# A change to a kernel

A Trainium2 kernel in Tile for eight cores. Each change is traced through the code before it is run; then its result is given, and at the end why.

## The inputs

From the reference program:

~~~python
kernel_name = 'mk_decoder_preln_d1_seqx_r4_e0352e'
~~~

The reference program's inputs, by name, type and shape, before any split over the cores:

~~~text
x: bfloat16 [4, 512, 256]
ctx_1024: bfloat16 [4, 1601, 256]
L0_attn_Wq: bfloat16 [256, 1024]
L0_attn_Wk: bfloat16 [256, 1024]
L0_attn_Wv: bfloat16 [256, 1024]
L0_attn_Wo: bfloat16 [1024, 256]
L0_attn_bo: bfloat16 [256]
L0_attn_rel_pos_bias: bfloat16 [16, 256]
L0_xattn_Wq: bfloat16 [256, 256]
L0_xattn_bq: bfloat16 [256]
L0_xattn_Wkv: bfloat16 [512, 256]
L0_xattn_bkv: bfloat16 [512]
L0_xattn_q_gamma: bfloat16 [16]
L0_xattn_k_gamma: bfloat16 [16]
L0_ffn_classifier_weight: bfloat16 [40, 256]
L0_ffn_e_score_correction_bias: bfloat16 [40]
L0_ffn_gate_up_proj: bfloat16 [40, 256, 256]
L0_ffn_down_proj: bfloat16 [32, 256, 128]
~~~

## The kernel

This version passes the check below.

~~~python
from concourse import mybir
import concourse.bass as bass
from contextlib import ExitStack
F = mybir.dt.float32
B = mybir.dt.bfloat16
I32 = mybir.dt.int32
AF = mybir.ActivationFunctionType
OP = mybir.AluOpType
AX = mybir.AxisListType.X
PSUM = bass.MemoryType.PSUM
DRAM = bass.MemoryType.DRAM
RMS_EPS = 1.1920928955078125e-07
def input_shard_spec():
    b = (("core_a", "core_b"), None, None)
    return {"x": b, "ctx_1024": b}
def kernel(tc, ins, outs):
    with ExitStack() as es:
        _body(tc, tc.nc, {k: v[:] for k, v in ins.items()}, outs, es)
def _body(tc, nc, ins, outs, es):
    def pool(name, bufs, stack=es, **k):
        return stack.enter_context(tc.tile_pool(name=name, bufs=bufs, **k))
    cst = pool("cst", 1)
    wk = pool("wk", 1)
    pt = pool("pt", 1)
    psX = {n: pool("ps" + n, 1, space=PSUM) for n in ("xa", "xb", "gA", "gB")}
    psW = pool("psW", 1, space=PSUM)
    psA = pool("psA", 1, space=PSUM)
    drm = pool("drm", 1, space=DRAM)
    early_es = ExitStack()
    ear = pool("ear", 1, stack=early_es)
    V, S, G, T = nc.vector, nc.scalar, nc.gpsimd, nc.tensor
    def ap(t, off, dims):
        a = t[:]
        return bass.AP(a.tensor, a.offset + off, dims)
    x = ins["x"][0]
    xnv = x.rearrange("(c k p) d -> c p k d", p=128, k=2)
    xov = x.rearrange("(c p two) d -> two p c d", p=128, two=2)
    xkt = [ear.tile([128, 2, 256], B, name=f"xkt{c}") for c in range(2)]
    xo = cst.tile([128, 2, 256], B, name="xo")
    rpb = ear.tile([16, 256], B, name="rpb")
    w3 = {n: ear.tile([128, 2, 1024], B, name="w" + n) for n in ("Wk", "Wq", "Wv")}
    ctxT = ear.tile([128, 2, 1664], B, name="ctxT")
    WkvT = ear.tile([128, 2, 512], B, name="WkvT")
    WqxT = cst.tile([128, 2, 256], B, name="WqxT")
    WcT = cst.tile([128, 2, 64], B, name="WcT")
    WcT2 = cst.tile([128, 2, 16], B, name="WcT2")
    WgT = [cst.tile([128, 2, 2048], B, name=f"WgT{i}") for i in range(4)]
    WdT = [cst.tile([128, 1, 2048], B, name=f"WdT{i}") for i in range(4)]
    ctx = ins["ctx_1024"][0]
    TR = nc.sync.dma_start_transpose
    E_ = mybir.EngineType
    es.enter_context(tc.manual_schedule(engines={E_.SP}))
    ms = ExitStack()
    ms.enter_context(tc.manual_schedule())
    S.preload_act_table_set("natural_log_exp_and_others")
    nc.sync.dma_start(out=rpb[:], in_=ins["L0_attn_rel_pos_bias"])
    nc.sync.dma_start(out=xkt[0][:], in_=xnv[0])
    nc.sync.dma_start(out=xkt[1][:], in_=xnv[1])
    def ldw(n):
        nc.sync.dma_start(out=w3[n][:], in_=ins["L0_attn_" + n].rearrange("(c p) n -> p c n", p=128))
    ldw("Wk")
    ldw("Wq")
    warm = cst.tile([128, 512], B, name="warm")
    V.memset(warm[:], 0.0)
    wps = psA.tile([128, 512], F, name="a")
    for _ in range(9):
        T.matmul(wps[:], lhsT=warm[:, 0:128], rhs=warm[:], start=True, stop=True)
    hg = nc.gpsimd.partition_id() % 2
    pm = ear.tile([128, 3, 64], B, name="pm")
    flip = ear.tile([128, 128], B, name="flip")
    ident = cst.tile([128, 128], B, name="ident")
    G.memset(pm[:], 0.0)
    for k, base in enumerate((-126, -127, -126)):
        G.affine_select(out=pm[:, k], in_=pm[:, k], compare_op=OP.not_equal, fill=1.0, base=base, pattern=[[2, 64]], channel_multiplier=1)
    G.tensor_copy(flip[:], pm[:].rearrange("p a b -> p (a b)")[:, bass.ds(hg * 64, 128)])
    def bcast(name, src, n, p=None):
        t = (p or cst).tile([128, n], B, name=name)
        G.dma_start(out=t[:], in_=src.partition_broadcast(128))
        return t
    E = ear.tile([16, 256], B, name="E")
    S.activation(E[:], rpb[:], AF.Exp, scale=1.0 / 64)
    TB0 = ear.tile([16, 384], B, name="TB0")
    TB1 = ear.tile([16, 386], B, name="TB1")
    ps_ = E[:].ap[0][0]
    V.memset(TB0[:, 0:128], 0.0)
    V.memset(TB1[:, 0:129], 0.0)
    V.tensor_copy(TB0[:, 128:256], ap(E, 255, [[ps_, 16], [-2, 128]]))
    V.tensor_copy(TB0[:, 256:384], E[:, 0:1].to_broadcast([16, 128]))
    V.tensor_copy(TB1[:, 129:257], ap(E, 254, [[ps_, 16], [-2, 128]]))
    V.tensor_copy(TB1[:, 257:386], E[:, 0:1].to_broadcast([16, 129]))
    tbl = drm.tile([16, 2, 384], B, name="tbl")
    G.dma_start(out=tbl[:, 0, :], in_=TB0[:])
    G.dma_start(out=tbl[:, 1, :], in_=TB1[:, bass.ds(hg, 384)])
    G.dma_start(out=w3["Wv"][:], in_=ins["L0_attn_Wv"].rearrange("(c p) n -> p c n", p=128))
    EBT = ear.tile([128, 16, 320], B, name="EBT")
    nc.sync.dma_start(out=EBT[0:64], in_=ap(tbl, 1, [[1, 64], [768, 16], [1, 320]]))
    nc.sync.dma_start(out=EBT[64:128], in_=ap(tbl, 384 + 1, [[1, 64], [768, 16], [1, 320]]))
    bkv = bcast("bkv", ins["L0_xattn_bkv"], 512)
    G.memset(ident[:], 1.0)
    G.affine_select(out=ident[:], in_=ident[:], compare_op=OP.is_equal, fill=0.0, base=0, pattern=[[-1, 128]], channel_multiplier=1)
    TR(out=WkvT[:], in_=ins["L0_xattn_Wkv"])
    TR(out=ctxT[:, :, 0:512], in_=ctx[0:512, :])
    Wo = ear.tile([128, 8, 256], B, name="Wo")
    nc.sync.dma_start(out=Wo[:], in_=ins["L0_attn_Wo"].rearrange("(c p) n -> p c n", p=128))
    TR(out=ctxT[:, :, 512:1024], in_=ctx[512:1024, :])
    TR(out=WqxT[:], in_=ins["L0_xattn_Wq"])
    TR(out=ctxT[:, :, 1024:1600], in_=ctx[1024:1600, :])
    VV = ear.tile([128, 4, 16, 65], B, name="VV")
    G.memset(VV[:, :, :, 64:65], 1.0)
    kbs = [ear.tile([128, 2, 16, 32], B, name=f"kb{i}") for i in range(3)]
    KxT = cst.tile([128, 13, 4, 128], B, name="KxT")
    Vx = cst.tile([128, 13, 16, 17], B, name="Vx")
    qbs = [cst.tile([128, 16, 32], B, name=f"qb{c}") for c in range(2)]
    bkview = bkv[:].rearrange("p (a two) -> p two a", two=2)
    eps5 = cst.tile([128, 1], F, name="eps5")
    epsr = cst.tile([128, 1], F, name="epsr")
    V.memset(eps5[:], 1e-5)
    V.memset(epsr[:], RMS_EPS)
    QB = [cst.tile([128, 4, 4, 128], B, name=f"QB{c}") for c in range(2)]
    nm_ = {}
    xbs = []
    def mems():
        for k in range(3):
            G.memset(kbs[k][:].bitcast(F), 0.0)
        G.dma_start(out=xo[:], in_=xov[bass.ds(hg, 1), :, :, :].rearrange("o p c d -> (o p) c d"))
        bo = nm_["bo"] = bcast("bo", ins["L0_attn_bo"], 256)
        nm_["bqx"] = bcast("bqx", ins["L0_xattn_bq"], 256)
        gq = bcast("gq", ins["L0_xattn_q_gamma"], 16)
        gk = bcast("gk", ins["L0_xattn_k_gamma"], 16)
        for c in range(2):
            G.memset(qbs[c][:].bitcast(F), 0.0)
        for c in range(2):
            G.memset(QB[c][:].bitcast(F), 0.0)
        G.memset(Vx[:, :, :, 16:17], 1.0)
        with nc.allow_non_contiguous_dma(reason="one row"):
            G.dma_start(out=ctxT[:, :, 1600:1601], in_=ctx[1600:1601, :].rearrange("o (c p) -> p c o", p=128))
        nm_["esb"] = bcast("esb", ins["L0_ffn_e_score_correction_bias"], 40)
        for c in range(2):
            xb = cst.tile([128, 256], F, name=f"xb{c}")
            G.tensor_tensor(xb[:], xo[:, c, :], bo[:], OP.add)
            xbs.append(xb)
        gqk = nm_["gqk"] = cst.tile([128, 16], F, name="gqk")
        G.tensor_tensor(gqk[:], gq[:], gk[:], OP.mult)
        G.tensor_scalar(gqk[:], gqk[:], 0.25, None, OP.mult)
    def rsqrt_act(out, var, n, scale, eps, np_=128):
        t = wk.tile([128, n], F, name=f"lnv{n}", bufs=2)
        S.activation(t[0:np_], var, AF.Ln, scale=scale, bias=eps[0:np_])
        S.activation(out, t[0:np_], AF.Exp, scale=-0.5)
    def rsqrt_dve(out, var, eps):
        ve = wk.tile([128, 1], F, name="ve")
        xh = wk.tile([128, 1], F, name="xh")
        t = wk.tile([128, 1], F, name="nt")
        V.tensor_scalar(ve[:], var, eps, None, OP.add)
        V.tensor_scalar(out.bitcast(I32), ve[:].bitcast(I32), -0.5, 1597463007.0, OP.mult, OP.add)
        V.tensor_scalar(xh[:], ve[:], -0.5, None, OP.mult)
        for _ in range(2):
            V.tensor_scalar(t[:], out, out, xh[:], OP.mult, OP.mult)
            V.scalar_tensor_tensor(out, t[:], 1.5, out, op0=OP.add, op1=OP.mult)
    def ln_gen(srcs, dsts, act=True):
        n = len(srcs)
        mv = wk.tile([128, n, 2], F, name=f"mv{n}", bufs=2)
        rs = wk.tile([128, n], F, name=f"rs{n}", bufs=2)
        for i, s in enumerate(srcs):
            st = wk.tile([128, 6], F, name="bst", bufs=2)
            V.bn_stats(st[:], s)
            V.bn_aggr(mv[:, i, :], st[:])
        yield
        if act:
            rsqrt_act(rs[:], mv[:, :, 1], n, 1.0, eps5)
        else:
            rsqrt_dve(rs[:], mv[:, 0, 1:2], 1e-5)
        for i, (s, d) in enumerate(zip(srcs, dsts)):
            V.tensor_scalar(d, s, mv[:, i, 0:1], rs[:, i:i + 1], OP.subtract, OP.mult)
    def ln(srcs, dsts, act=True):
        for _ in ln_gen(srcs, dsts, act):
            pass
    xT = ear.tile([128, 2, 512], B, name="xT")
    KT = ear.tile([128, 8, 512], B, name="KT")
    QT = ear.tile([128, 8, 256], B, name="QT")
    x1 = [cst.tile([128, 256], F, name=f"x1_{c}") for c in range(2)]
    x2 = [cst.tile([128, 256], F, name=f"x2_{c}") for c in range(2)]
    xps = xT[:].ap[0][0]
    ebs = EBT[:].ap[0][0]
    rot = [0]
    def big(dtype=F, shape=(128, 1024), tag=None):
        if tag is None:
            tag = ("xa", "xb")[rot[0] % 2]
            rot[0] += 1
        if tag == "w":
            return psW.tile(list(shape), dtype, name="w")
        return psX[tag].tile(list(shape), dtype, name="s" + tag)
    grot = [0]
    def gtag():
        grot[0] += 1
        return ("gA", "gB")[grot[0] % 2]
    def ev2(dst, src):
        n = dst.shape[1] // 2
        V.tensor_copy(dst[:, 0:n], src[:, 0:n])
        S.copy(dst[:, n:], src[:, n:])
    def lnT(c):
        xn = [wk.tile([128, 256], B, name=f"xn{i}") for i in range(2)]
        ln([xkt[c][:, i, :] for i in range(2)], [t[:] for t in xn])
        p = psA.tile([128, 2, 256], B, name="a")
        for d in range(2):
            for i in range(2):
                T.transpose(p[:, d, i * 128:(i + 1) * 128], xn[i][:, d * 128:(d + 1) * 128], flip[:])
        V.tensor_copy(xT[:, :, c * 256:(c + 1) * 256], p[:])
    def kproj(c, j0, n, tag, cp):
        p = big(F, (128, n, 256), tag)
        for j in range(n):
            for d in range(2):
                T.matmul(p[:, j, :], lhsT=w3["Wk"][:, d, (j0 + j) * 128:(j0 + j + 1) * 128], rhs=xT[:, d, c * 256:(c + 1) * 256], start=d == 0, stop=d == 1)
        cp(KT[:, j0:j0 + n, c * 256:(c + 1) * 256], p[:])
    def qproj(c, j0, n, tag, cp):
        p = big(F, (128, n, 128), tag)
        for j in range(n):
            for d in range(2):
                rhs = ap(xT, d * 512 + c * 256 + 63, [[xps, 128], [128, 2], [-1, 64]])
                T.matmul(p[:, j, :], lhsT=w3["Wq"][:, d, (j0 + j) * 128:(j0 + j + 1) * 128], rhs=rhs, start=d == 0, stop=d == 1)
        cp(QT[:, j0:j0 + n, c * 128:(c + 1) * 128], p[:])
    def vproj(kt, j0, n, tag, cp):
        p = big(F, (128, n, 512), tag)
        for j in range(n):
            for d in range(2):
                T.matmul(p[:, j, :], lhsT=xT[:, d, kt * 128:(kt + 1) * 128], rhs=w3["Wv"][:, d, (j0 + j) * 512:(j0 + j + 1) * 512], start=d == 0, stop=d == 1)
        cp(VV[:, kt, 8 * j0:8 * (j0 + n), 0:64], p[:].rearrange("p t (a b) -> p (t a) b", b=64))
    def selfattn(c):
        nk = 2 * c + 2
        ppu = 2 // (c + 1)
        O = wk.tile([128, 16, 64], B, name="O", bufs=2)
        box = [None]
        def spv(u, P2):
            for j in range(ppu):
                for b in range(2):
                    hd = 2 * (u * ppu + j) + b
                    if c == 1 and b == 0:
                        box[0] = psW.tile([128, 2, 65], F, name="w")
                    if c == 0 and hd % 4 == 0:
                        box[0] = (psA if c == 0 and hd % 8 == 4 else psW).tile([128, 4, 65], F, name="a" if c == 0 and hd % 8 == 4 else "w")
                    acc = box[0]
                    na = 4 if c == 0 else 2
                    for kr in range(nk):
                        T.matmul(acc[:, hd % na, :], lhsT=P2[:, b, j, kr, :], rhs=VV[:, nk - 1 - kr, hd, :], start=(hd % na == 0 and kr == 0), stop=(kr == nk - 1), skip_group_check=True)
                    if hd % na == na - 1:
                        r = wk.tile([128, na], F, name=f"r{na}", bufs=2)
                        V.reciprocal(r[:], acc[:, :, 64])
                        V.tensor_tensor(O[:, hd - na + 1:hd + 1, :], acc[:, :, 0:64], r[:].unsqueeze(2).to_broadcast([128, na, 64]), OP.mult)
        P2s = {}
        def S_(u):
            if c == 0:
                s0 = big(F, (128, 2, ppu, nk, 128))
                sv = [s0[:, 0], s0[:, 1]]
            else:
                tt = [big(F, (128, ppu, nk, 128), t) for t in ("gA", "gB")]
                sv = [t[:] for t in tt]
            for j in range(ppu):
                hp = u * ppu + j
                for kr in range(nk):
                    kt = nk - 1 - kr
                    for b in range(2):
                        T.matmul(sv[b][:, j, kr, :], lhsT=KT[64 * b:64 * b + 64, hp, kt * 128:(kt + 1) * 128], rhs=QT[64 * b:64 * b + 64, hp, c * 128:(c + 1) * 128], start=True, stop=True)
            def later():
                P = pt.tile([128, 2, ppu, nk, 128], B, name="P", bufs=5)
                P2 = pt.tile([128, 2, ppu, nk, 128], B, name="P2", bufs=5)
                if c == 0:
                    S.activation(P[:], s0[:], AF.Exp, scale=1.0 / 64)
                for b in range(2):
                    if c:
                        S.activation(P[:, b], sv[b], AF.Exp, scale=1.0 / 64)
                    h0 = 2 * u * ppu + b
                    eb = ap(EBT, h0 * 320, [[ebs, 128], [640, ppu], [64, nk], [1, 128]])
                    V.tensor_tensor(P2[:, b], P[:, b], eb, OP.mult)
                P2s[u] = P2
            return later
        def PV_(u):
            spv(u, P2s.pop(u))
        def OT_():
            OT = wk.tile([128, 8, 128], B, name="OT")
            of = O[:].rearrange("p a b -> p (a b)")
            p = psW.tile([128, 8, 128], B, name="w")
            for i in range(8):
                T.transpose(p[:, i, :], of[:, i * 128:(i + 1) * 128], ident[:])
            V.tensor_copy(OT[:], p[:])
            box[0] = OT
        def Wo_():
            y = psW.tile([128, 256], F, name="w")
            for i in range(8):
                T.matmul(y[:], lhsT=box[0][:, i, :], rhs=Wo[:, i, :], start=i == 0, stop=i == 7)
            V.tensor_tensor(x1[c][:], y[:], xbs[c][:], OP.add)
        return S_, PV_, OT_, Wo_
    def ctxkv(k0, act, tags):
        n = 2 if k0 < 12 else 1
        m = 128 if k0 < 12 else 65
        kn = wk.tile([128, 2, 256], B, name="kn", bufs=3)
        sq = wk.tile([128, 2, 256], B, name="sq", bufs=2)
        ss = wk.tile([128, 32], F, name="ss", bufs=2)
        rr = wk.tile([128, 32], F, name="rr", bufs=2)
        def part(i):
            kt = k0 + i
            p = big(F, (128, 512), tags[i])
            for d in range(2):
                T.matmul(p[0:m, :], lhsT=ctxT[:, d, kt * 128:kt * 128 + m], rhs=WkvT[:, d, :], start=d == 0, stop=d == 1)
            pv = p[0:m].rearrange("p (a two) -> p two a", two=2)
            V.tensor_tensor(kn[0:m, i], pv[:, 0], bkview[0:m, 0], OP.add)
            (S.copy if act else V.tensor_copy)(Vx[0:m, kt, :, 0:16], pv[:, 1].rearrange("p (a b) -> p a b", b=16))
            if i < n - 1:
                return None
            if act:
                S.activation(sq[0:m, 0:n], kn[0:m, 0:n], AF.Square)
            else:
                V.tensor_tensor(sq[0:m, 0:n], kn[0:m, 0:n], kn[0:m, 0:n], OP.mult)
            V.tensor_reduce(ss[0:m, 0:n * 16], sq[0:m, 0:n].rearrange("p n (a b) -> p (n a) b", b=16), axis=AX, op=OP.add)
            kb = kbs[k0 // 2 % 3]
            def later():
                rsqrt_act(rr[0:m, 0:n * 16], ss[0:m, 0:n * 16], n * 16, 1.0 / 16, epsr, m)
                G.tensor_tensor(kb[0:m, 0:n, :, 0:16].rearrange("p n a b -> p (n a) b"), kn[0:m, 0:n].rearrange("p n (a b) -> p (n a) b", b=16), rr[0:m, 0:n * 16].unsqueeze(2).to_broadcast([m, n * 16, 16]), OP.mult)
                TR(out=KxT[:, k0:k0 + n].rearrange("p k g b -> p (k g) b"), in_=kb[:, 0:n].rearrange("p k a b -> p (k a b)"))
            return later
        return part
    def ctxnow(k0):
        f = ctxkv(k0, True, (gtag(), gtag()))
        f(0)
        f(1)()
    def qprep(c):
        xn = wk.tile([128, 256], B, name="xnq", bufs=2)
        yield from ln_gen([x1[c][:]], [xn[:]])
        yield
        p = psW.tile([128, 2, 128], B, name="w")
        for d in range(2):
            T.transpose(p[:, d, :], xn[:, d * 128:(d + 1) * 128], ident[:])
        xnT = wk.tile([128, 2, 128], B, name="xnT", bufs=2)
        V.tensor_copy(xnT[:], p[:])
        yield
        pq = psW.tile([128, 256], F, name="w")
        for d in range(2):
            T.matmul(pq[:], lhsT=xnT[:, d, :], rhs=WqxT[:, d, :], start=d == 0, stop=d == 1)
        q = wk.tile([128, 16, 16], F, name="q")
        V.tensor_tensor(q[:].rearrange("p a b -> p (a b)"), pq[:], nm_["bqx"][:], OP.add)
        sq = wk.tile([128, 16, 16], F, name="qsq")
        V.tensor_tensor(sq[:], q[:], q[:], OP.mult)
        ss = wk.tile([128, 16], F, name="qss")
        V.tensor_reduce(ss[:], sq[:], axis=AX, op=OP.add)
        rr = wk.tile([128, 16], F, name="qrr")
        qg = wk.tile([128, 16, 16], F, name="qg")
        G.tensor_tensor(qg[:], q[:], nm_["gqk"][:].unsqueeze(1).to_broadcast([128, 16, 16]), OP.mult)
        yield
        rsqrt_act(rr[:], ss[:], 16, 1.0 / 16, epsr)
        V.tensor_tensor(qbs[c][:, :, 0:16], qg[:], rr[:].unsqueeze(2).to_broadcast([128, 16, 16]), OP.mult)
        yield
        qbf = qbs[c][:].rearrange("p a b -> p (a b)")
        pT = psW.tile([128, 4, 128], B, name="w")
        for d in range(4):
            T.transpose(pT[:, d, :], qbf[:, d * 128:(d + 1) * 128], ident[:])
        for j in range(4):
            V.tensor_copy(QB[c][32 * j:32 * j + 32, :, j, :], pT[32 * j:32 * j + 32])
        G.tensor_tensor(x1[c][:], x1[c][:], bkview[:, 1], OP.add)
        yield
    units = [(q, g) for q in range(3) for g in range(4)] + [(3, 0)]
    def scores(c, quad, g, hs, tiled=False):
        m = 65 if quad == 3 else 128
        ts = [big(F, (128, 2, 4, 128), ("xa", "xb")[h]) for h in hs]
        if tiled:
            for i in range(4):
                for j in range(4):
                    kt, gg = (12, i) if quad == 3 else (4 * quad + i, g)
                    T.matmul(ts[j // 2][0:m, j % 2, i, :], lhsT=KxT[32 * j:32 * j + 32, kt, gg, 0:m], rhs=QB[c][32 * j:32 * j + 32, gg, j, :], start=True, stop=True)
        else:
            for h, t in zip(hs, ts):
                for i in range(2):
                    kt, gg = (12, 2 * h + i) if quad == 3 else (4 * quad + 2 * h + i, g)
                    T.matmul(t[0:m, i], lhsT=KxT[:, kt, gg, 0:m], rhs=QB[c][:, gg], start=True, stop=True)
        return ts
    accs = [None, None]
    def pv(c, quad, g, h, P, tiled=False):
        m = 65 if quad == 3 else 128
        first = accs[c] is None
        if first:
            accs[c] = psA.tile([128, 16, 17], F, name="a")
        for a in range(2):
            for b in range(4):
                i, j = (b, 2 * h + a) if tiled else (2 * h + a, b)
                kt, gg = (12, i) if quad == 3 else (4 * quad + i, g)
                T.matmul(accs[c][:, 4 * gg + j, :], lhsT=P[0:m, a, b, :], rhs=Vx[0:m, kt, 4 * gg + j, :], start=first, stop=kt == (11 if c else 12), skip_group_check=True)
                first = False
    def xfinish(c, h0=0, h1=16):
        acc = accs[c]
        n = h1 - h0
        r = wk.tile([128, 16], F, name="r16")
        V.reciprocal(r[:, 0:n], acc[:, h0:h1, 16])
        o = wk.tile([128, 16, 16], F, name="ox")
        V.tensor_tensor(o[:, 0:n], acc[:, h0:h1, 0:16], r[:, 0:n].unsqueeze(2).to_broadcast([128, n, 16]), OP.mult)
        V.tensor_tensor(x2[c][:, 16 * h0:16 * h1], o[:, 0:n].rearrange("p a b -> p (a b)"), x1[c][:, 16 * h0:16 * h1], OP.add)
        if c == 1:
            for k in range(h0 // 4, h1 // 4):
                V.bn_stats(st4[:, k, :], x2[1][:, 64 * k:64 * k + 64])
    st4 = cst.tile([128, 4, 6], F, name="st4")
    def xloop(steps, wide):
        o1 = units[0:8] + units[12:13] + units[8:12]
        order = [(0, q, g) for q, g in units] + [(1, q, g) for q, g in o1]
        t = scores(*order[0], (0, 1))
        tl = False
        due = {}
        pend = None
        for n, (c, q, g) in enumerate(order):
            m = 65 if q == 3 else 128
            nt, ntl = [], n in wide
            for k in range(2):
                h = 2 * n + k
                P = pt.tile([128, 2, 4, 128], B, name="P", bufs=5)
                S.activation(P[0:m], t[k][0:m], AF.Exp)
                for f in due.pop(h, ()):
                    f()
                if n + 1 < len(order):
                    if not ntl:
                        nt += scores(*order[n + 1], (k,))
                    elif k == 1:
                        nt += scores(*order[n + 1], (0, 1), True)
                if pend is not None:
                    pv(*pend)
                pend = (c, q, g, k, P, tl)
                if n in (12, 25) and k == 1:
                    pv(*pend)
                    pend = None
                    if c == 0:
                        xfinish(0)
                    else:
                        xfinish(1, 12, 16)
                if n == 25 and k == 0:
                    xfinish(1, 0, 12)
                for f in steps.get(h, ()):
                    r = f()
                    if r is not None:
                        due.setdefault(h + r[0], []).append(r[1])
            t, tl = nt, ntl
        for h in sorted(due):
            for f in due[h]:
                f()
    late = {}
    def router(c):
        st = late[c]
        xn, xnT = st["xn"], st["xnT"]
        pl = psW.tile([128, 40], F, name="w")
        for d in range(2):
            T.matmul(pl[:], lhsT=xnT[:, d, :], rhs=WcT[:, d, 0:40], start=d == 0, stop=d == 1)
        yield
        nm = wk.tile([128, 1], F, name="nm")
        V.tensor_reduce(nm[:], pl[:], axis=AX, op=OP.max, negate=True)
        yield
        e = wk.tile([128, 40], F, name="e")
        sm = wk.tile([128, 1], F, name="sm")
        S.activation(e[:], pl[:], AF.Exp, bias=nm[:], accum_out=sm[:])
        r1 = wk.tile([128, 1], F, name="r1")
        V.reciprocal(r1[:], sm[:])
        sel = wk.tile([128, 40], F, name="sel")
        V.scalar_tensor_tensor(sel[:], e[:], r1[:], nm_["esb"][:], op0=OP.mult, op1=OP.add)
        m8 = wk.tile([128, 8], F, name="m8")
        V.max(m8[:], sel[:])
        w = wk.tile([128, 40], F, name="w")
        V.scalar_tensor_tensor(w[:], sel[:], m8[:, 5:6], e[:], op0=OP.is_ge, op1=OP.mult)
        wb = st["wb"]
        V.tensor_scalar(wb[:, 0:32], w[:, 0:32], r1[:], 2.5 if c else 1.25, OP.mult, OP.mult)
        yield
        pw = psW.tile([128, 128], B, name="w")
        T.transpose(pw[:], wb[:], ident[:])
        wT = wk.tile([32, 128], B, name="wT")
        V.tensor_copy(wT[:], pw[0:32])
        wd = drm.tile([32, 128], B, name=f"wd{c}")
        nc.sync.dma_start(out=wd[:], in_=wT[:])
        wbc = st["wbc"]
        for i in range(4):
            nc.sync.dma_start(out=wbc[:, 8 * i:8 * i + 8, :], in_=wd[8 * i:8 * i + 8, :].rearrange("a b -> (a b)").partition_broadcast(128))
        zs = wk.tile([128, 1], F, name="zs")
        V.tensor_reduce(zs[:], w[:, 32:40], axis=AX, op=OP.add)
        V.tensor_scalar(zs[:], zs[:], r1[:], 2.5, OP.mult, OP.mult)
        V.scalar_tensor_tensor(st["xz"][:], xn[:], zs[:], x2[c][:], op0=OP.mult, op1=OP.add)
        yield
    def moe_front(c):
        st = late[c]
        xn, xnT = st["xn"], st["xnT"]
        if c == 0:
            ln([x2[c][:]], [xn[:]], act=False)
        else:
            mv = wk.tile([128, 2], F, name="mvl")
            rs = wk.tile([128, 1], F, name="rsl")
            V.bn_aggr(mv[:], st4[:])
            rsqrt_dve(rs[:], mv[:, 1:2], 1e-5)
            V.tensor_scalar(xn[:], x2[c][:], mv[:, 0:1], rs[:], OP.subtract, OP.mult)
        yield
        p = psW.tile([128, 2, 128], B, name="w")
        for d in range(2):
            T.transpose(p[:, d, :], xn[:, d * 128:(d + 1) * 128], ident[:])
        V.tensor_copy(xnT[:], p[:])
        yield
    def moe_gu(c, e0, n, tag):
        st = late[c]
        xnT, t2a = st["xnT"], st["t2"]
        gu_ = big(F, (128, 2, n, 128), tag)
        for j in range(n):
            ex = e0 + j
            wt = WgT[ex // 8]
            for k in range(2):
                for d in range(2):
                    o0 = (ex % 8) * 256 + k * 128
                    T.matmul(gu_[:, k, j, :], lhsT=wt[:, d, o0:o0 + 128], rhs=xnT[:, d, :], start=d == 0, stop=d == 1, skip_group_check=True)
        def later():
            th = wk.tile([128, n, 128], B, name=f"th{n}", bufs=2)
            t2v = t2a[:, e0:e0 + n, :]
            if c:
                ub = wk.tile([128, n, 128], B, name=f"ub{n}", bufs=2)
                S.activation(th[:], gu_[:, 0], AF.Silu)
                S.copy(ub[:], gu_[:, 1])
                V.tensor_tensor(t2v, th[:], ub[:], OP.mult)
                return
            t1 = wk.tile([128, n, 128], B, name=f"t1{n}", bufs=2)
            S.activation(th[:], gu_[:, 0], AF.Tanh, scale=0.5)
            V.scalar_tensor_tensor(t1[:], th[:], 1.0, gu_[:, 0], op0=OP.add, op1=OP.mult)
            V.tensor_tensor(t2v, t1[:], gu_[:, 1], OP.mult)
        return later
    def warmup(k, tag):
        p = big(F, (128, 512), tag)
        for _ in range(k):
            T.matmul(p[:], lhsT=warm[:, 0:128], rhs=warm[:], start=True, stop=True)
    def moe_t3(c, g):
        st = late[c]
        V.tensor_tensor(st["t2"][:, 8 * g:8 * g + 8, :], st["t2"][:, 8 * g:8 * g + 8, :], st["wbc"][:, 8 * g:8 * g + 8, :], OP.mult)
    def moe_y(c, g):
        st = late[c]
        if g == 0:
            st["y"] = (psA if c else psW).tile([128, 256], F, name="a" if c else "w")
        y = st["y"]
        for j in range(8):
            ex = 8 * g + j
            T.matmul(y[:], lhsT=st["t2"][:, ex, :], rhs=WdT[g][:, 0, j * 256:(j + 1) * 256], start=ex == 0, stop=ex == 31)
        if g == 3:
            V.tensor_tensor(st["fin"][:], y[:], st["xz"][:], OP.add)
    every = [None, None]
    def gather(c):
        ev = late[c]["every"]
        with tc.collective(replica_groups=[list(range(8))], shared_outs=[ev[:]], sems=1) as cc:
            (recv,) = cc.sems
            cc.remote_dma_broadcast_einops(ev[:], late[c]["fin"][:], remote_sem=recv, repeat="R p f -> S p R f")
            cc.wait_inc(recv, 16, acquire=[ev[:]])
        o = outs[0]
        oap = o[:]
        for i in range(2):
            dst = bass.AP(oap.tensor, oap.offset + c * 128 * 512 + i * 2 * 131072, [[512, 128], [131072, 2], [1, 512]])
            (S if c and i else nc.sync).dma_start(out=dst, in_=ev[:, 4 * i:4 * i + 4, :].rearrange("p (b t) d -> p b (t d)", t=2))
    def run(gen, n=None):
        k = 0
        for _ in gen:
            k += 1
            if n is not None and k >= n:
                return False
        return True
    def chain(*gs):
        for g in gs:
            yield from g
    def drive(main, bg, per):
        for _ in main:
            for _ in range(per):
                next(bg, None)
    lnT(0)
    ms.close()
    mems()
    kproj(0, 0, 4, "xa", ev2)
    kproj(0, 4, 4, "xb", ev2)
    qproj(0, 0, 4, "gA", V.tensor_copy)
    qproj(0, 4, 4, "gB", S.copy)
    lnT(1)
    S_, PV_, OT_, Wo_ = selfattn(0)
    S_(0)()
    S_(1)()
    vproj(0, 0, 1, "gA", V.tensor_copy)
    vproj(0, 1, 1, "gB", S.copy)
    vproj(1, 0, 1, "gA", V.tensor_copy)
    vproj(1, 1, 1, "gB", S.copy)
    PV_(0)
    S_(2)()
    PV_(1)
    S_(3)()
    PV_(2)
    PV_(3)
    OT_()
    Wo_()
    run(qprep(0))
    ctxnow(0)
    ctxnow(2)
    for k in range(4):
        kproj(1, 2 * k, 2, gtag(), S.copy)
    qproj(1, 0, 4, gtag(), S.copy)
    qproj(1, 4, 4, gtag(), S.copy)
    ctxnow(4)
    for k in range(4):
        vproj(2 + k // 2, k % 2, 1, gtag(), S.copy)
    ctxnow(6)
    ctxnow(8)
    S1, PV1, OT1, Wo1 = selfattn(1)
    es.enter_context(tc.manual_schedule())
    def moeload():
        gu = ins["L0_ffn_gate_up_proj"]
        dn = ins["L0_ffn_down_proj"]
        TR(out=WcT[:, :, 0:32], in_=ins["L0_ffn_classifier_weight"][0:32, :])
        TR(out=WcT2[:], in_=ins["L0_ffn_classifier_weight"][24:40, :])
        for i in range(4):
            TR(out=WgT[i][:], in_=gu[8 * i:8 * i + 8].rearrange("e i h -> (e i) h"))
        for i in range(4):
            TR(out=WdT[i][:], in_=dn[8 * i:8 * i + 8].rearrange("e h i -> (e h) i"))
        G.tensor_copy(WcT[:, :, 32:40], WcT2[:, :, 8:16])
    steps = {}
    def at(h, *fs):
        steps.setdefault(h, []).extend(fs)
    def adv(g, tag=None):
        return lambda: (next(g, None), tag)[1]
    qp1 = qprep(1)
    def s1(u):
        return (1, S1(u))
    def kvp(f, i):
        r = f(i)
        return None if r is None else (4, r)
    c10, c12 = ctxkv(10, False, ("w", "w")), ctxkv(12, False, ("gA",))
    for k in range(8):
        at(k, lambda k=k: s1(k))
        at(2 + k, lambda k=k: PV1(k))
    at(0, lambda: kvp(c10, 0))
    at(1, lambda: kvp(c10, 1))
    at(10, lambda: kvp(c12, 0))
    at(11, moeload)
    at(11, OT1)
    at(12, Wo1, adv(qp1))
    at(15, adv(qp1))
    at(16, adv(qp1))
    at(17, adv(qp1))
    at(20, adv(qp1))
    at(22, adv(qp1))
    def openlate():
        early_es.close()
        lat = pool("lat", 1, reuse_waits="tile")
        for c in range(2):
            late[c] = dict(
                xn=lat.tile([128, 256], B, name=f"lxn{c}"), xnT=lat.tile([128, 2, 128], B, name=f"lxnT{c}"),
                t2=lat.tile([128, 32, 128], B, name=f"lt2{c}"), wbc=lat.tile([128, 32, 128], B, name=f"lwbc{c}"),
                wb=lat.tile([128, 128], B, name=f"lwb{c}"), xz=lat.tile([128, 256], F, name=f"lxz{c}"),
                fin=lat.tile([128, 256], B, name=f"lfin{c}"), every=lat.tile([128, 8, 256], B, name=f"lev{c}"))
            G.memset(late[c]["wb"][:], 0.0)
    at(25, openlate)
    g0 = {}
    def open0():
        g0.update(f=moe_front(0), r=router(0))
    at(26, open0)
    nx = lambda k: (lambda: (next(g0[k], None), None)[1])
    at(27, nx("f"))
    at(29, nx("f"))
    at(31, nx("r"))
    for k in range(8):
        at(31 + 2 * k, lambda k=k: (2, moe_gu(0, 4 * k, 2, "gA")), lambda k=k: (2, moe_gu(0, 4 * k + 2, 2, "gB")))
    at(33, nx("r"))
    at(34, nx("r"))
    at(36, nx("r"))
    for g in range(4):
        h = (42, 44, 46, 48)[g]
        at(h, lambda g=g: moe_t3(0, g))
        at(h + 2, lambda g=g: moe_y(0, g))
    at(51, lambda: gather(0))
    xloop(steps, set(range(15, 24)))
    warmup(8, "xa")
    fr, ro = moe_front(1), router(1)
    next(fr)
    next(fr)
    next(ro)
    plan = [("xa", 4), ("xb", 4), ("gA", 2), ("gB", 2)] * 2 + [("xa", 4), ("xb", 4)]
    pend, e0 = [], 0
    for k, (tag, n) in enumerate(plan):
        pend.append(moe_gu(1, e0, n, tag))
        e0 += n
        if k in (0, 1):
            next(ro)
        if k == 2:
            run(ro)
        if k >= 2:
            pend.pop(0)()
    for f in pend:
        f()
    for g in range(4):
        moe_t3(1, g)
        moe_y(1, g)
    gather(1)
~~~

## The check

Each version is built for the chip and then run in the instruction-level simulator with its race detector on. The run must end, and the outputs must be finite and agree with the reference within bounds. A version can fail by a data race, a semaphore race, a deadlock, NaN or inf, wrong values, a read of memory that it has not written, or a refusal by the build. The simulator fills memory that was never written with NaN and refuses most reads of bytes that still belong to an earlier tile. Tile gives a tile its slot at its first write; tiles of one tag take their slots in the order in which the code first writes them, while other ready work may be reordered; a deadlock over slots is found when the kernel is built.

## Change 1, to the kernel above

~~~diff
--- before.py
+++ after.py
@@ -116,6 +116,42 @@
     epsr = cst.tile([128, 1], F, name="epsr")
     V.memset(eps5[:], 1e-5)
     V.memset(epsr[:], RMS_EPS)
+    okt = cst.tile([128, 34], F, name="okt")
+    rsum = cst.tile([128, 2, 16], F, name="rsum")
+    okb = cst.tile([128, 2], B, name="okb")
+    every_ok = cst.tile([128, 8, 2], B, name="every_ok")
+    def ok_inputs():
+        G.memset(okt[:, 33:34], 1.0)
+        am = cst.tile([128, 33], F, name="am")
+        G.tensor_scalar(am[:, 0:16], nm_["gqk"][:], 4.375, None, OP.is_le)
+        G.tensor_scalar(am[:, 16:32], nm_["gqk"][:], -4.375, None, OP.is_ge)
+        V.tensor_reduce(okt[:, 32:33], am[:, 0:32], axis=AX, op=OP.min)
+        V.tensor_reduce(am[0:16, 32:33], rpb[:], axis=AX, op=OP.max, apply_absolute_value=True)
+        V.tensor_scalar(okt[0:16, 33:34], am[0:16, 32:33], 1280.0, None, OP.is_le)
+    def ok_sums(c):
+        o = okt[:, 16 * c:16 * c + 16]
+        G.tensor_scalar(o, rsum[:, c], 1e-20, None, OP.is_ge)
+        lo = wk.tile([128, 16], F, name="oklo")
+        G.tensor_scalar(lo[:], rsum[:, c], 1e20, None, OP.is_le)
+        G.tensor_tensor(o, o, lo[:], OP.mult)
+    def ok_send():
+        with nc.allow_low_precision(reason="zeros and ones"):
+            V.tensor_reduce(okb[:, 0:1], okt[:], axis=AX, op=OP.min)
+        V.tensor_copy(okb[:, 1:2], okb[:, 0:1])
+        with tc.collective(replica_groups=[list(range(8))], shared_outs=[every_ok[:]], sems=1) as cc:
+            (recv,) = cc.sems
+            cc.remote_dma_broadcast_einops(every_ok[:], okb[:], remote_sem=recv, repeat="R p f -> S p R f")
+            cc.wait_inc(recv, 16, acquire=[every_ok[:]])
+    def ok_flag():
+        okc = cst.tile([128, 1], F, name="okc")
+        V.tensor_reduce(okc[:], every_ok[:, :, 0], axis=AX, op=OP.min)
+        p = big(F, (1, 1), "gB")
+        T.matmul(p[:], lhsT=okc[:], rhs=ones1[:], start=True, stop=True)
+        flag = cst.tile([1, 1], I32, name="flag")
+        V.tensor_scalar(flag[:], p[:], 127.5, None, OP.is_lt)
+        return flag
+    ones1 = cst.tile([128, 1], F, name="ones1")
+    V.memset(ones1[:], 1.0)
     QB = [cst.tile([128, 4, 4, 128], B, name=f"QB{c}") for c in range(2)]
     nm_ = {}
     xbs = []
@@ -142,6 +178,7 @@
         gqk = nm_["gqk"] = cst.tile([128, 16], F, name="gqk")
         G.tensor_tensor(gqk[:], gq[:], gk[:], OP.mult)
         G.tensor_scalar(gqk[:], gqk[:], 0.25, None, OP.mult)
+        ok_inputs()
     def rsqrt_act(out, var, n, scale, eps, np_=128):
         t = wk.tile([128, n], F, name=f"lnv{n}", bufs=2)
         S.activation(t[0:np_], var, AF.Ln, scale=scale, bias=eps[0:np_])
@@ -242,9 +279,9 @@
                     for kr in range(nk):
                         T.matmul(acc[:, hd % na, :], lhsT=P2[:, b, j, kr, :], rhs=VV[:, nk - 1 - kr, hd, :], start=(hd % na == 0 and kr == 0), stop=(kr == nk - 1), skip_group_check=True)
                     if hd % na == na - 1:
-                        r = wk.tile([128, na], F, name=f"r{na}", bufs=2)
-                        V.reciprocal(r[:], acc[:, :, 64])
-                        V.tensor_tensor(O[:, hd - na + 1:hd + 1, :], acc[:, :, 0:64], r[:].unsqueeze(2).to_broadcast([128, na, 64]), OP.mult)
+                        r = rsum[:, c, hd - na + 1:hd + 1]
+                        V.reciprocal(r, acc[:, :, 64])
+                        V.tensor_tensor(O[:, hd - na + 1:hd + 1, :], acc[:, :, 0:64], r.unsqueeze(2).to_broadcast([128, na, 64]), OP.mult)
         P2s = {}
         def S_(u):
             if c == 0:
@@ -287,6 +324,7 @@
             for i in range(8):
                 T.matmul(y[:], lhsT=box[0][:, i, :], rhs=Wo[:, i, :], start=i == 0, stop=i == 7)
             V.tensor_tensor(x1[c][:], y[:], xbs[c][:], OP.add)
+            ok_sums(c)
         return S_, PV_, OT_, Wo_
     def ctxkv(k0, act, tags):
         n = 2 if k0 < 12 else 1
@@ -634,7 +672,10 @@
     at(22, adv(qp1))
     def openlate():
         early_es.close()
-        lat = pool("lat", 1, reuse_waits="tile")
+        openlat("lat", lat_es)
+    lat_es = ExitStack()
+    def openlat(pn, stack):
+        lat = pool(pn, 1, stack=stack, reuse_waits="tile")
         for c in range(2):
             late[c] = dict(
                 xn=lat.tile([128, 256], B, name=f"lxn{c}"), xnT=lat.tile([128, 2, 128], B, name=f"lxnT{c}"),
@@ -661,12 +702,14 @@
         at(h, lambda g=g: moe_t3(0, g))
         at(h + 2, lambda g=g: moe_y(0, g))
     at(51, lambda: gather(0))
+    at(41, ok_send)
     xloop(steps, set(range(15, 24)))
     warmup(8, "xa")
     fr, ro = moe_front(1), router(1)
     next(fr)
     next(fr)
     next(ro)
+    flag = ok_flag()
     plan = [("xa", 4), ("xb", 4), ("gA", 2), ("gB", 2)] * 2 + [("xa", 4), ("xb", 4)]
     pend, e0 = [], 0
     for k, (tag, n) in enumerate(plan):
@@ -684,3 +727,142 @@
         moe_t3(1, g)
         moe_y(1, g)
     gather(1)
+    def slow_attn(st):
+        se = pool("slow", 1, stack=st)
+        xk = se.tile([128, 4, 256], B, name="xk")
+        nc.sync.dma_start(out=xk[:], in_=x.rearrange("(t p) d -> p t d", p=128))
+        ws = {}
+        for n in ("Wq", "Wk", "Wv"):
+            ws[n] = se.tile([128, 2, 1024], B, name="s" + n)
+            nc.sync.dma_start(out=ws[n][:], in_=ins["L0_attn_" + n].rearrange("(c p) n -> p c n", p=128))
+        wo = se.tile([128, 8, 256], B, name="sWo")
+        nc.sync.dma_start(out=wo[:], in_=ins["L0_attn_Wo"].rearrange("(c p) n -> p c n", p=128))
+        rb = se.tile([16, 256], B, name="rb")
+        nc.sync.dma_start(out=rb[:], in_=ins["L0_attn_rel_pos_bias"])
+        ta = se.tile([16, 1026], B, name="ta")
+        V.memset(ta[:, 0:513], -3e38)
+        V.tensor_copy(ta[:, 513:769], ap(rb, 255, [[rb[:].ap[0][0], 16], [-1, 256]]))
+        V.tensor_copy(ta[:, 769:1026], rb[:, 0:1].to_broadcast([16, 257]))
+        tb = se.tile([16, 1024], B, name="tb")
+        G.tensor_copy(tb[:], ta[:, bass.ds(nc.gpsimd.partition_id() % 2 + 1, 1024)])
+        td = drm.tile([16, 1024], B, name="td")
+        nc.sync.dma_start(out=td[:], in_=tb[:])
+        xkn = se.tile([128, 4, 256], B, name="xkn")
+        xon = se.tile([128, 2, 256], B, name="xon")
+        for i in range(2):
+            ln([xk[:, 2 * i + t, :] for t in range(2)], [xkn[:, 2 * i + t, :] for t in range(2)])
+        ln([xo[:, t, :] for t in range(2)], [xon[:, t, :] for t in range(2)])
+        xkT = se.tile([128, 2, 512], B, name="xkT")
+        xoT = se.tile([128, 2, 256], B, name="xoT")
+        for src, dst, n in ((xkn, xkT, 4), (xon, xoT, 2)):
+            p = psA.tile([128, 2, n * 128], B, name="a")
+            for d in range(2):
+                for t in range(n):
+                    T.transpose(p[:, d, t * 128:(t + 1) * 128], src[:, t, d * 128:(d + 1) * 128], ident[:])
+            w = n * 128
+            if n == 4:
+                dst = bass.AP(dst[:].tensor, dst[:].offset + w - 1, [dst[:].ap[0], [w, 2], [-1, w]])
+            else:
+                dst = dst[:]
+            V.tensor_copy(dst, p[:])
+        k_, q_, v_ = (se.tile([128, a, b], B, name=n) for a, b, n in ((8, 512, "sk"), (8, 256, "sq"), (4, 1024, "sv")))
+        for i in range(8):
+            for wn, rhs, dst in (("Wk", xkT, k_[:, i, :]), ("Wq", xoT, q_[:, i, :])):
+                p = big(F, (128, dst.shape[1]), gtag())
+                for d in range(2):
+                    T.matmul(p[:], lhsT=ws[wn][:, d, i * 128:(i + 1) * 128], rhs=rhs[:, d, :], start=d == 0, stop=d == 1)
+                V.tensor_copy(dst, p[:])
+            t, b = i // 2, i % 2
+            p = big(F, (128, 512), gtag())
+            for d in range(2):
+                T.matmul(p[:], lhsT=xkT[:, d, t * 128:(t + 1) * 128], rhs=ws["Wv"][:, d, b * 512:(b + 1) * 512], start=d == 0, stop=d == 1)
+            S.copy(v_[:, t, b * 512:(b + 1) * 512], p[:])
+        so = se.tile([128, 16, 64], B, name="so")
+        bia = se.tile([128, 512], B, name="bia")
+        sb = se.tile([128, 512], F, name="sb")
+        ex = se.tile([128, 512], B, name="ex")
+        exT = se.tile([128, 4, 128], B, name="exT")
+        nm = se.tile([128, 1], F, name="snm")
+        mm = se.tile([128, 2], F, name="smm")
+        sm = se.tile([128, 1], F, name="ssm")
+        ot = se.tile([128, 8, 128], B, name="sot")
+        xe = se.tile([128, 1601], B, name="xe")
+        xeT = se.tile([128, 13, 128], B, name="xeT")
+        ox = se.tile([128, 16, 16], F, name="sox")
+        for c in range(2):
+            for h in range(16):
+                nc.sync.dma_start(out=bia[:], in_=ap(td, h * 1024 + 1 + 256 * c, [[2, 128], [1, 512]]))
+                b = 64 * (h % 2)
+                p = big(F, (128, 512), gtag())
+                T.matmul(p[:], lhsT=q_[b:b + 64, h // 2, c * 128:(c + 1) * 128], rhs=k_[b:b + 64, h // 2, :], start=True, stop=True)
+                V.tensor_tensor(sb[:], p[:], bia[:], OP.add)
+                V.tensor_reduce(nm[:], sb[:], axis=AX, op=OP.max, negate=True)
+                V.tensor_scalar(nm[:], nm[:], 1.0 / 64, None, OP.mult)
+                S.activation(ex[:], sb[:], AF.Exp, scale=1.0 / 64, bias=nm[:], accum_out=sm[:])
+                V.reciprocal(sm[:], sm[:])
+                pT = psW.tile([128, 4, 128], B, name="w")
+                for t in range(4):
+                    T.transpose(pT[:, t, :], ex[:, t * 128:(t + 1) * 128], ident[:])
+                V.tensor_copy(exT[:], pT[:])
+                po = psA.tile([128, 64], F, name="a")
+                for t in range(4):
+                    T.matmul(po[:], lhsT=exT[:, t, :], rhs=v_[:, t, h * 64:(h + 1) * 64], start=t == 0, stop=t == 3)
+                V.tensor_scalar(so[:, h, :], po[:], sm[:], None, OP.mult)
+            of = so[:].rearrange("p a b -> p (a b)")
+            pT = psW.tile([128, 8, 128], B, name="w")
+            for t in range(8):
+                T.transpose(pT[:, t, :], of[:, t * 128:(t + 1) * 128], ident[:])
+            V.tensor_copy(ot[:], pT[:])
+            y = psW.tile([128, 256], F, name="w")
+            for t in range(8):
+                T.matmul(y[:], lhsT=ot[:, t, :], rhs=wo[:, t, :], start=t == 0, stop=t == 7)
+            V.tensor_tensor(x1[c][:], y[:], xbs[c][:], OP.add)
+            run(qprep(c))
+            for h in range(16):
+                g, j = h // 4, h % 4
+                pp = [big(F, (128, 8, 128), t) for t in ("xa", "xb")]
+                for kt in range(13):
+                    m = 128 if kt < 12 else 65
+                    T.matmul(pp[kt // 8][:, kt % 8, 0:m], lhsT=QB[c][32 * j:32 * j + 32, g, j, :], rhs=KxT[32 * j:32 * j + 32, kt, g, 0:m], start=True, stop=True)
+                pf = [t[:].rearrange("p a b -> p (a b)") for t in pp]
+                V.tensor_reduce(mm[:, 0:1], pf[0], axis=AX, op=OP.max)
+                V.tensor_reduce(mm[:, 1:2], pf[1][:, 0:577], axis=AX, op=OP.max)
+                V.tensor_reduce(nm[:], mm[:], axis=AX, op=OP.max, negate=True)
+                S.activation(xe[:, 0:1024], pf[0], AF.Exp, bias=nm[:])
+                S.activation(xe[:, 1024:1601], pf[1][:, 0:577], AF.Exp, bias=nm[:])
+                for k0, n in ((0, 8), (8, 5)):
+                    pT = psW.tile([128, 8, 128], B, name="w")
+                    for i in range(n):
+                        m = 128 if k0 + i < 12 else 65
+                        T.transpose(pT[0:m, i, :], xe[:, (k0 + i) * 128:(k0 + i) * 128 + m], ident[:])
+                    nf = min(n, 12 - k0)
+                    V.tensor_copy(xeT[:, k0:k0 + nf], pT[:, 0:nf])
+                    if nf < n:
+                        V.tensor_copy(xeT[0:65, 12], pT[0:65, nf])
+                po = psA.tile([128, 17], F, name="a")
+                for kt in range(13):
+                    m = 128 if kt < 12 else 65
+                    T.matmul(po[:], lhsT=xeT[0:m, kt, :], rhs=Vx[0:m, kt, h, :], start=kt == 0, stop=kt == 12)
+                V.reciprocal(sm[:], po[:, 16:17])
+                V.tensor_scalar(ox[:, h, :], po[:, 0:16], sm[:], None, OP.mult)
+            V.tensor_tensor(x2[c][:], ox[:].rearrange("p a b -> p (a b)"), x1[c][:], OP.add)
+            if c == 1:
+                for k in range(4):
+                    V.bn_stats(st4[:, k, :], x2[1][:, 64 * k:64 * k + 64])
+    def slow_moe(st):
+        openlat("lats", st)
+        for c in range(2):
+            run(moe_front(c))
+            run(router(c))
+            for e in range(0, 32, 2):
+                moe_gu(c, e, 2, gtag())()
+            for g in range(4):
+                moe_t3(c, g)
+                moe_y(c, g)
+            gather(c)
+    fl = nc.values_load(flag[0:1, 0:1], min_val=0, max_val=1, skip_runtime_bounds_check_because="result of a comparison")
+    lat_es.close()
+    with tc.If(fl > 0, preferred_fallthrough_block=False):
+        for f in (slow_attn, slow_moe):
+            with ExitStack() as st:
+                f(st)
~~~

### Trace

1. The hunks, in order.
 - Cst: new tiles `okt` [128,34], `rsum` [128,2,16], `okb` [128,2], `every_ok` [128,8,2], `ones1`, and on first call `am`, `okc`, `flag`.
 - Functions: `ok_inputs`, `ok_sums`, `ok_send` (a third collective, one semaphore), `ok_flag` (PSUM tag `sgB`).
 - `mems()` calls `ok_inputs()`.
 - `spv`: `r` moves from wk tags `r4`/`r2` into slices of `rsum`.
 - `Wo_` calls `ok_sums(c)`, with wk tag `oklo`.
 - `openlate` is split. Pool `lat` goes on `lat_es`, so it can be closed early.
 - `at(41, ok_send)` is added, and `flag = ok_flag()` comes before `plan`.
 - The tail adds `slow_attn`, `slow_moe`, `values_load`, `lat_es.close()` and a `tc.If` with two pool scopes, two more `gather` calls and further output writes.

2. Does every byte of `okt` have a writer before `V.tensor_reduce(okb[:, 0:1], okt[:], ...)`? Columns 0..15 come from `ok_sums(0)` and 16..31 from `ok_sums(1)`. Column 32 comes from the reduce over `am[:, 0:32]`, and column 33 from `G.memset(okt[:, 33:34], 1.0)` on all partitions, then rows 0..15 again. `Wo1` stands at step 12 and `ok_send` at 41. `am[0:16, 32:33]` is written before it is read, and its other rows are not read. All 34 columns are covered.

3. Does `rsum` cover what `ok_sums` reads? For c=0, na=4: hd=3 writes 0:4, hd=7 writes 4:8, hd=15 writes 12:16. For c=1, na=2: hd=1 writes 0:2, a middle hd=7 writes 6:8, hd=15 writes 14:16. Each is a distinct region, written once in the fast path, so the loss of two buffers brings no reuse. `r.unsqueeze(2).to_broadcast([128, na, 64])` gets a [128,na] slice as before. The readers on GpSimd touch SBUF only. This is sound.

4. Could the flag be 1 for ordinary inputs? `gqk` is 0.25·gq·gk, tested against ±4.375; `rpb` is tested raw against 1280; reciprocals of sums are tested between 1e-20 and 1e20. The input generator is not printed, but gammas and biases of ordinary size pass. A row's sum includes its own key, so it is positive. `every_ok` then holds ones, `okc` is 1, and the fp32 matmul gives 128 ones summed, 128.0. `is_lt` 127.5 gives 0. The predicted value is 0, and a 1 would still be an integer in the `min_val`/`max_val` range.

5. Collective operands: `okb` [128,2] into `every_ok` [128,8,2] has the form of `fin` [128,256] into [128,8,256]. Both columns of `okb` are written, 4 bytes per partition. `cc.wait_inc(recv, 16, acquire=[every_ok[:]])` precedes the reduce over `every_ok[:, :, 0]`. Could it meet crossbar transposes? `moeload` is issued at step 11, and Tile serializes transposes against remote sends. The Trainium skill's hang guide requires a core's remote writes, arriving ones too, to be kept apart from its transposes. The arrival side rests on the collective's hidden ready exchange, which the printed lines do not show.

6. Is there a wait cycle? Every core issues `ok_send` at 41, then `gather(0)` at 51, then `gather(1)`: the same order everywhere. The data that `ok_send` sends depend on steps up to 12 only. `ok_flag` takes the `sgB` slot; its predecessor there is the last `moe_gu(0, ..., "gB")` at step 45, evicted by its `later` at 47. The next user is plan entry k=3, after the flag's evacuation by VectorE. No cycle appears.

7. SBUF space, in bytes with 32-byte padding.
 - cst: 92000 before, plus 160+128+32+32+160+32+32+32 = 608, gives 92608.
 - wk: about 28192 without `r4`/`r2`, plus `oklo` 64, gives 28256.
 - pt: ten tiles of 2048, 20480.
 - early: 2048+512+12288+6656+2048+384+256+512+768+800+10240+4096+8320+6144+2048+8192+4096 = 69408.

 The sum is 210752, against about 208 KiB. It fits, with about 2,100 to spare.

8. Does `slow` fit where `early` stood? `xk` 2048, three weights 12288, `wo` 4096, `rb` 512, `ta` about 2080, `tb` 2048, `xkn`/`xon` 3072, `xkT`/`xoT` 3072, q/k/v 20480, `so` 2048, `bia`/`sb`/`ex`/`exT` 5120, `sot` 2048, `xe` about 3232, `xeT` 3328, `sox` 1024, smalls 96: about 66600, under 69408. `lats` repeats lat's 46592. Both fit since `lat_es.close()` comes first.

9. PSUM in the slow path: `xa`/`xb` tiles (128,8,128) fp32 are 4 KiB, as in the fast path. `gA`/`gB` have at most 512 fp32, one bank. `psW` [128,8,128] bf16 and `psA` [128,2,512] bf16 are 2 KiB. That makes 2+2+1+1+1+1 = 8 banks. Each matmul output stays within a bank: `pp[kt // 8][:, kt % 8, 0:m]` is 128 columns at multiples of 128. Transposes write bf16 from bf16. Row tiles change with h, but `xa`/`xb` have one slot each, so the softmax reads of one head separate the writes of the next. PSUM holds.

10. Slow-path indices. `tb` takes ta[hg+1 : hg+1025], at most 1026, equal to the width of `ta`. The `bia` load peaks at 1+256+254+511 = 1022 within a row of 1024. With reversed keys the index into `ta` is 513 + (q−k): masked below 513, `rb[255-d]` up to 768, `rb[0]` beyond. Keys and values share the reversed `xkT`, so they agree. For kt=12, m=65, and `pf[1][:, 0:577]` is 512+65. `xeT[0:65, 12]` comes from `pT[0:65, 4]`. These are consistent.

11. Does anything in the slow path read a closed tile? `ident`, `xo`, `xbs`, `Vx`, `KxT`, `QB`, `WgT`, `WdT`, `WcT`, `st4` and `bkv` are all in cst. `flip`, `Wo` and `w3` are not used there; weights are reloaded. `x1` is rewritten before `qprep` adds to it. `late[c]` is rebuilt by `openlat("lats", st)` before `moe_front`. No stale read is found.

12. Is the If itself admissible? `flag` is int32, written by VectorE from a one-column PSUM tile. `values_load` reads it before the block. Whether the builder takes collectives, pools and `reuse_waits` inside `tc.If` under `manual_schedule` is not shown in the printed lines. All cores receive the same eight values, so they branch alike.

13. Weighing: no certain fault was found. The riskiest new access is the read of `every_ok`, closed by `cc.wait_inc(recv, 16, acquire=[every_ok[:]])`. The remaining doubt is a builder refusal around the conditional block. The forecast is that the check passes with the slow branch not taken.

Verdict before the run: it passes the check (chance of passing: 76 in 100).

### Result

The version passed the check.

## Why change 1 passed

A near version deadlocked:

~~~text
concourse.bass_interp.DeadlockException: Deadlock detected!
Tile w_2226 (needed by I-2227, InstMatmult from kernel.py::149) is waiting for a slot of tag 'w' (without tag= or offset=, a tile's tag is its name) of pool 'psW' (bufs=1); all of that tag's slots are held by w_2221.
If the tiles on a line above must be live at the same time, raise bufs= for their tag or give some of them another tag.
Core 0, ins I-2229, InstTensorScalarPtr from kernel.py::151 deadlocked waiting for instruction I-2227, InstMatmult from kernel.py::149 to complete in instruction I-2229
[cut]
~~~

From that version to this one:

~~~diff
--- before.py
+++ after.py
@@ -146,5 +146,5 @@
         okc = cst.tile([128, 1], F, name="okc")
         V.tensor_reduce(okc[:], every_ok[:, :, 0], axis=AX, op=OP.min)
-        p = psW.tile([1, 1], F, name="w")
+        p = big(F, (1, 1), "gB")
         T.matmul(p[:], lhsT=okc[:], rhs=ones1[:], start=True, stop=True)
         flag = cst.tile([1, 1], I32, name="flag")
@@ -741,9 +741,9 @@
         nc.sync.dma_start(out=rb[:], in_=ins["L0_attn_rel_pos_bias"])
         ta = se.tile([16, 1026], B, name="ta")
-        V.tensor_copy(ta[:, 0:257], rb[:, 0:1].to_broadcast([16, 257]))
-        V.tensor_copy(ta[:, 257:513], rb[:])
-        V.memset(ta[:, 513:1026], -3e38)
+        V.memset(ta[:, 0:513], -3e38)
+        V.tensor_copy(ta[:, 513:769], ap(rb, 255, [[rb[:].ap[0][0], 16], [-1, 256]]))
+        V.tensor_copy(ta[:, 769:1026], rb[:, 0:1].to_broadcast([16, 257]))
         tb = se.tile([16, 1024], B, name="tb")
-        G.tensor_copy(tb[:], ta[:, bass.ds((nc.gpsimd.partition_id() + 1) % 2, 1024)])
+        G.tensor_copy(tb[:], ta[:, bass.ds(nc.gpsimd.partition_id() % 2 + 1, 1024)])
         td = drm.tile([16, 1024], B, name="td")
         nc.sync.dma_start(out=td[:], in_=tb[:])
@@ -760,5 +760,10 @@
                 for t in range(n):
                     T.transpose(p[:, d, t * 128:(t + 1) * 128], src[:, t, d * 128:(d + 1) * 128], ident[:])
-            V.tensor_copy(dst[:], p[:])
+            w = n * 128
+            if n == 4:
+                dst = bass.AP(dst[:].tensor, dst[:].offset + w - 1, [dst[:].ap[0], [w, 2], [-1, w]])
+            else:
+                dst = dst[:]
+            V.tensor_copy(dst, p[:])
         k_, q_, v_ = (se.tile([128, a, b], B, name=n) for a, b, n in ((8, 512, "sk"), (8, 256, "sq"), (4, 1024, "sv")))
         for i in range(8):
@@ -787,5 +792,5 @@
         for c in range(2):
             for h in range(16):
-                nc.sync.dma_start(out=bia[:], in_=ap(td, h * 1024 + 511 - 256 * c, [[-2, 128], [1, 512]]))
+                nc.sync.dma_start(out=bia[:], in_=ap(td, h * 1024 + 1 + 256 * c, [[2, 128], [1, 512]]))
                 b = 64 * (h % 2)
                 p = big(F, (128, 512), gtag())
~~~

The place most likely to break is `flag = ok_flag()`, between `next(ro)` and the next resumption of `ro`. That `next(ro)` runs `router(1)` to its first yield. The yield leaves `pl` written in `psW`, which has one slot for tag `w`. The readers of `pl`, `V.tensor_reduce(nm[:], pl[:], ...)` and the Exp activation, come only with later `next(ro)` calls at k = 0 and 1.

The near version took `ok_flag`'s result from `psW.tile([1, 1], F, name="w")`. Its matmul (I-2227) needed w_2226 while w_2221 held the slot. The message names no variable, but w_2221 is `pl`: the tag has one slot, and the code writes no other tile of tag `w` between `pl` and that matmul. I-2229 is the `flag` comparison waiting for that matmul. It precedes `pl`'s reduce on VectorE, so under the manual schedule the slot could never be released.

Here `p = big(F, (1, 1), "gB")` takes tag `sgB`. That slot's last tile is the `moe_gu(0, ..., "gB")` issued at step 45 and read out at 47. Its next user is plan entry k=3, after the `flag` comparison has read `p` out. So nothing the flag waits for stands behind it. The other three hunks lie in `slow_attn`, later in the code, and change no tile's tag. The rule comes from the message and code: under the manual schedule, a one-slot tag must not be asked for again before the holder's last reader is issued, where that reader then stands behind the new tile's user on the same engine.

The trace in hindsight. The forecast was right. Step 6 decided it: it names `sgB`'s previous holder, the read-out at 47 and the next user k=3. It did not mention that `pl` holds `psW` there. The sums in steps 7 and 8 recount to 210752, about 2,100 spare, and 66592 for `slow`. Step 4 rested on unprinted inputs. Step 12 left open whether the builder takes the conditional block; the pass settles that it does. The slow branch's arithmetic is not run if the flag is 0, as step 4 predicts; step 5's chip doubt about transposes stays open.

To carry over. When a new PSUM use is slipped between two resumptions of a generator, check which one-slot tags the suspended generator still holds and whether their readers come later on the same in-order engine.
